# A change to a kernel

A Trainium2 kernel in Tile for eight cores. Each change is traced through the code before it is run; then its result is given, and at the end why.

## The inputs

From the reference program:

~~~python
kernel_name = 'mk_recurrent_d1_jaxref_r8_b968c3'
_drawn_inputs = setup_float32
def setup_float32(seed: int=0):
    np.random.seed(seed)
    _w = jnp.asarray
    def _L0_attn_setup():
        import jax, jax.numpy as jnp
        import numpy as np
        H, P, N, DM = (32, 64, 64, 128)
        DI = H * P
        TH = H * (N // 2)
        DPROJ = 2 * DI + 2 * N + H + TH + H
        def _rms(x, w, eps=1e-05):
            return x * jax.lax.rsqrt(jnp.mean(x * x, -1, keepdims=True) + eps) * w
        key = jax.random.key(0)
        ks = jax.random.split(key, 5)
        return {'u': jax.random.normal(ks[0], (2, 256, DM), jnp.float32), 'in_proj_w': jax.random.normal(ks[1], (DPROJ, DM), jnp.float32) * (1.0 / np.sqrt(DM)), 'dt_bias': jax.random.normal(ks[2], (H,), jnp.float32), 'A_log': jnp.log(jax.random.uniform(ks[3], (H,), jnp.float32, 1.0, 16.0)), 'D': jnp.ones((H,), jnp.float32), 'B_norm_w': jnp.ones((N,), jnp.float32), 'C_norm_w': jnp.ones((N,), jnp.float32), 'B_bias': jnp.ones((H, N), jnp.float32), 'C_bias': jnp.ones((H, N), jnp.float32), 'norm_w': jnp.ones((DI,), jnp.float32), 'out_proj_w': jax.random.normal(ks[4], (DM, DI), jnp.float32) * (1.0 / np.sqrt(DI))}
    _L0_attn_in = _L0_attn_setup()
    def _L0_ffn_setup():
        import jax, jax.numpy as jnp
        import numpy as np
        FP8_E4M3_MAX = 448.0
        def fake_quant_fp8(t):
            amax = jnp.max(jnp.abs(t))
            scale = FP8_E4M3_MAX / jnp.maximum(amax, 1e-12)
            q = (t * scale).astype(jnp.float8_e4m3fn).astype(jnp.float32)
            return q / scale
        key = jax.random.key(0)
        k1, k2, k3 = jax.random.split(key, 3)
        d_in, d_out = (128, 128)
        x = jax.random.normal(k1, (4, 1024, d_in), dtype=jnp.float32)
        weight = jax.random.normal(k2, (d_out, d_in), dtype=jnp.float32) * (1.0 / np.sqrt(d_in))
        bias = jax.random.normal(k3, (d_out,), dtype=jnp.float32) * 0.01
        return {'x': x, 'weight': weight, 'bias': bias}
    _L0_ffn_in = _L0_ffn_setup()
    _d = {'L0_attn_u': _L0_attn_in['u'], 'L0_attn_in_proj_w': _L0_attn_in['in_proj_w'], 'L0_attn_dt_bias': _L0_attn_in['dt_bias'], 'L0_attn_A_log': _L0_attn_in['A_log'], 'L0_attn_D': _L0_attn_in['D'], 'L0_attn_B_norm_w': _L0_attn_in['B_norm_w'], 'L0_attn_C_norm_w': _L0_attn_in['C_norm_w'], 'L0_attn_B_bias': _L0_attn_in['B_bias'], 'L0_attn_C_bias': _L0_attn_in['C_bias'], 'L0_attn_norm_w': _L0_attn_in['norm_w'], 'L0_attn_out_proj_w': _L0_attn_in['out_proj_w'], 'L0_ffn_weight': _L0_ffn_in['weight'], 'L0_ffn_bias': _L0_ffn_in['bias']}
    _x0 = _d['L0_attn_u']
    _d['L0_attn_u'] = jax.random.normal(jax.random.fold_in(jax.random.key(0), 1), (4, 1024, 128), dtype=_x0.dtype)
    del _x0
    return _d
def setup_float32(seed=0):
    import zlib
    import numpy as np
    out = dict(_drawn_inputs(seed))
    spreads = {'L0_attn_D': (1.0, 0.6),
     'L0_attn_B_norm_w': (1.0, 0.6),
     'L0_attn_C_norm_w': (1.0, 0.6),
     'L0_attn_B_bias': (1.0, 0.6),
     'L0_attn_C_bias': (1.0, 0.6),
     'L0_attn_norm_w': (1.0, 0.2)}
    factors = {'L0_ffn_bias': 8.0}
    for name, (base, spread) in spreads.items():
        noise = np.random.default_rng([zlib.crc32(name.encode()), seed]).standard_normal(out[name].shape)
        drawn = base * np.exp(spread * noise) if base else spread * noise
        out[name] = jnp.asarray(drawn.astype(out[name].dtype))
    for name, factor in factors.items():
        out[name] = (out[name] * factor).astype(out[name].dtype)
    return out
def setup_inputs():
    return {k: jnp.asarray(v).astype(jnp.bfloat16) for k, v in setup_float32(0).items()}
~~~

## The kernel

This version passes the check below. Parts that the changes do not touch are left out, as marked.

~~~python
from contextlib import ExitStack
import numpy as np
import ml_dtypes
from concourse import mybir
import concourse.bass as bass
F = mybir.dt.float32
H = mybir.dt.bfloat16
H16 = mybir.dt.float16
I32 = mybir.dt.int32
A = mybir.AluOpType
AF = mybir.ActivationFunctionType
X = mybir.AxisListType.X
NCH = 8
# ... lines 14 to 26 left out
def _tables():
    bf = ml_dtypes.bfloat16
# ... lines 29 to 42 left out
    tb = np.concatenate([eye, um, z.reshape(128, 512), np.tile(neg, (1, 4)), sel.reshape(128, 512)], 1).astype(bf)
# ... lines 44 to 55 left out
    return tb, tf, rl.reshape(128, 10 * 512).astype(bf)
def kernel(tc, ins, outs):
    nc = tc.nc
    V, S, G, T = nc.vector, nc.scalar, nc.gpsimd, nc.tensor
    u = ins["L0_attn_u"]
    W = ins["L0_attn_in_proj_w"]
    out = outs[0]
    tb_np, tf_np, rl_np = _tables()
    pid = nc.sync.partition_id()
# ... lines 65 to 78 stand in the diff
        SILU = "silu_and_others"
        Br = [kp.tile([128, 2, 2, 512], H, name=f"Br{g}") for g in range(4)]
        Cr = [kp.tile([128, 2, 2, 512], H, name=f"Cr{g}") for g in range(4)]
        base = {}
        right = ExitStack()
        early = ExitStack()
        order = ExitStack()
        with tc.sbuf_pool(name="ka", bufs=1) as ka:
            ka1 = early.enter_context(tc.sbuf_pool(name="ka1", bufs=1, side="right"))
            xt = kp.tile([128, 8, 128], H, name="xt")
            nc.sync.dma_start(out=xt[:], in_=u[bass.ds(bt, 1), :, :].rearrange("o (c p) d -> p (o c) d", p=128))
            tb = kp.tile([128, 1792], H, name="tb")
# ... lines 91 to 94 left out
            hpi = kp.tile([128, 1], F, name="hpi")
            G.memset(hpi[:], float(np.pi / 2))
            mg = kp.tile([128, 1], F, name="mg")
            G.memset(mg[:], MAGIC)
            epst = kp.tile([128, 1], F, name="epst")
            G.memset(epst[:], 1e-5)
            ones = kp.tile([128, 512], H, name="ones")
            G.memset(ones[:], 1.0)
# ... lines 103 to 108 left out
            bcw = kp.tile([128, 1], H, name="bcw")
# ... lines 110 to 123 left out
            wx = ka.tile([128, 8, 128], H, name="wx")
            nc.sync.dma_start(out=wx[:], in_=W[bass.ds(hg * 1024 + 2048, 1024), :].rearrange("(q p) d -> p q d", p=128))
            wz = ka.tile([128, 8, 128], H, name="wz")
            nc.sync.dma_start(out=wz[:], in_=W[bass.ds(hg * 1024, 1024), :].rearrange("(q p) d -> p q d", p=128))
            RL = kp.tile([128, 10 * 512], H, name="RL")
# ... lines 129 to 133 left out
            Db = kp.tile([128, 16], H, name="Db")
            G.dma_start(out=Db[:], in_=ins["L0_attn_D"][:].partition_broadcast(128))
            fb = kp.tile([128, 128], H, name="fb")
            G.dma_start(out=fb[:], in_=ins["L0_ffn_bias"][:].partition_broadcast(128))
# ... lines 138 to 141 left out
            order.enter_context(tc.manual_schedule(engines={mybir.EngineType.Activation}))
            S.preload_act_table_set(LNEXP)
            st = ka1.tile([128, 8, 6], F, name="st")
            mv = ka1.tile([128, 8, 2], F, name="mv")
            for c in range(NCH):
                V.bn_stats(st[:, c, :], xt[:, c, :])
            for c in range(NCH):
                V.bn_aggr(mv[:, c, :], st[:, c, :])
            rstd = kp.tile([128, 8], F, name="rstd")
            S.activation(rstd[:], mv[:, :, 1], AF.Ln, bias=epst[:, 0:1])
            S.activation(rstd[:], rstd[:], AF.Exp, scale=-0.5)
            nmr = kp.tile([128, 8], F, name="nmr")
            V.scalar_tensor_tensor(nmr[:], mv[:, :, 0], -1.0, rstd[:], op0=A.mult, op1=A.mult)
            xn = ka1.tile([128, 8, 128], H, name="xn")
            for c in range(NCH):
                if c % 2 == 0:
# ... lines 158 to 171 stand in the diff
            xnT = ka.tile([128, 1026], H, name="xnT")
            G.memset(xnT[:, 1024:1026], 0.0)
            for h in range(2):
                ps = bank16()
                for i in range(4):
                    T.transpose(ps[:, i * 128:i * 128 + 128], xn[:, 4 * h + i, :], eye)
# ... lines 178 to 180 left out
            for h in range(2):
                ps = bankq()
                for c in range(4 * h):
                    T.matmul(ps[:], lhsT=xn[:, c, :], rhs=ones[:], start=(c == 0), stop=False)
                for i in range(4):
                    T.matmul(ps[:, i * 128:512], lhsT=xn[:, 4 * h + i, :], rhs=UM[:, 0:512 - 128 * i],
                             start=(h == 0 and i == 0), stop=(i == 3))
                sl = slice(h * 512, h * 512 + 512)
                S.activation(chi[:, sl], ps[:], AF.Copy, scale=INV_2PI)
                V.scalar_tensor_tensor(clo[:, sl], ps[:], INV_2PI, chi[:, sl], op0=A.mult, op1=A.subtract)
            bcwf = ka.tile([128, 1], F, name="bcwf")
            G.tensor_copy(bcwf[:], bcw[:])
# ... lines 193 to 195 left out
            for h in range(2):
                ps = bank()
                pbc.append(ps)
                for i in range(4):
                    c = 4 * h + i
                    T.matmul(ps[:, i * 128:i * 128 + 128], lhsT=xnT[:, c * 128:c * 128 + 128], rhs=wbcT[:, 0:128], start=True, stop=True)
# ... lines 202 to 206 left out
            for h in range(2):
                V.tensor_tensor(Bn[:, 4 * h:4 * h + 4].rearrange("p c x n -> p (c x) n"),
                                pbc[h][:].rearrange("p (a n) -> p a n", n=64),
                                ms[:, 4 * h:4 * h + 4, :].rearrange("p a b -> p (a b)").unsqueeze(2).to_broadcast([128, 8, 64]), op=A.mult)
            bi2 = ka1.tile([8, 2, 4, 32], H, name="bi2")
            for v in range(2):
                G.tensor_copy(bi2[:, v], bia[:, :, v * 32:v * 32 + 32])
            bcol = kp.tile([128, 2, 8], F, name="bcol")
            ps = bank16()
            for v in range(2):
                T.transpose(ps[:, v * 8:v * 8 + 8], bi2[:, v].rearrange("p m j -> p (m j)"), tb[0:8, 0:8])
            V.tensor_copy(bcol[:].rearrange("p v a -> p (v a)"), ps[:, 0:16])
            BnT = ka.tile([128, 1024], H, name="BnT")
            for h in range(2):
                ps = bank16()
                for i in range(4):
                    T.transpose(ps[:, i * 128:i * 128 + 128], Bn[:, 4 * h + i].rearrange("p x n -> p (x n)"), eye)
                V.tensor_scalar(BnT[:, h * 512:h * 512 + 512], ps[:, 0:512], bcwf[:, 0:1], None, op0=A.mult)
            for x_ in range(2):
                for v in range(2):
                    base[x_, v] = kp.tile([128, 1024], H, name=f"base{x_}{v}")
            def base_half(h):
                for x_ in range(2):
                    for v in range(2):
                        ps = bank()
                        T.matmul(ps[:], lhsT=selr[:, (2 * x_ + v) * 128:(2 * x_ + v) * 128 + 128], rhs=BnT[:, h * 512:h * 512 + 512], start=True, stop=True)
                        (S.copy if h else V.tensor_copy)(base[x_, v][:, h * 512:h * 512 + 512], ps[:])
            early.close()
            kw, kw2, kt = (right.enter_context(tc.sbuf_pool(name=n_, bufs=b_, side="right", reuse_waits="tile")) for n_, b_ in (("kw", 1), ("kw2", 2), ("kt", 5)))
            trig, red, ecs = {}, {}, {}
            def reduce_angle(g, h):
                sl = slice(h * 512, h * 512 + 512)
                ps = bankq()
                T.matmul(ps[:], lhsT=wthT[:, g * 128:g * 128 + 128], rhs=chi[:, sl], start=True, stop=False)
# ... lines 241 to 249 stand in the diff
                f, fa = red[g, h]
                t = kt.tile([128, 2, 512], H, name="trig")
                S.activation(t[:, 1, :], f[:], AF.Sin, scale=-TWO_PI)
                S.activation(t[:, 0, :], fa[:], AF.Sin, scale=-TWO_PI, bias=hpi[:, 0:1])
                trig[g, h] = t
# ... lines 255 to 275 stand in the diff
                S.copy(ec[:], ps[:])
                G.tensor_tensor(Er[g][:, h], Cr[g][:, h], ec[:].unsqueeze(1).to_broadcast([128, 2, 512]), op=A.mult)
            def angles(h):
                reduce_angle(0, h)
                reduce_angle(1, h)
                S.preload_act_table_set(SILU)
                sincos(0, h)
                reduce_angle(2, h)
                sincos(1, h)
                reduce_angle(3, h)
                sincos(2, h)
                sincos(3, h)
# ... lines 288 to 297 stand in the diff
                for j in range(4):
                    for m in range(4):
                        T.matmul(pss[m][:].rearrange("p (g t) -> p g t", g=4)[:, :, 32 * j:32 * j + 32], lhsT=zsel[32 * m:32 * m + 32, j, :],
# ... lines 301 to 307 stand in the diff
            psD = bank("psD")
            psDv = psD[:].rearrange("p (c k h) -> p c k h", k=4, h=16)
            for c in range(NCH):
                for sft in range(2):
                    T.matmul(psD[:, c * 64 + sft * 32:c * 64 + sft * 32 + 32],
                             lhsT=xnT[:, c * 128 + sft:c * 128 + sft + 128], rhs=wbcT[:, 128:160], start=True, stop=True)
            pv = psD[:].rearrange("p (a k h) -> p a k h", k=2, h=16)
            dtv = ka.tile([128, 16, 16], F, name="dtv")
            V.tensor_tensor(dtv[:], pv[:, :, 0, :], dtb[:].unsqueeze(1).to_broadcast([128, 16, 16]), op=A.add)
            na = ka.tile([128, 16, 16], F, name="na")
            V.scalar_tensor_tensor(na[:], dtv[:], -1.0, dtv[:], op0=A.mult, op1=A.min)
# ... lines 319 to 331 stand in the diff
            S.activation(lamv, el[:], AF.Exp, scale=-1.0)
            a = ka.tile([128, 8, 16], F, name="a")
            V.tensor_tensor(a[:], sp[:, :, 0, :], negA[:].unsqueeze(1).to_broadcast([128, 8, 16]), op=A.mult)
            psC = bank("psC")
            av = a[:].rearrange("p c h -> p (c h)")
            T.matmul(psC[:, 0:128], lhsT=U32, rhs=av, start=True, stop=True)
            T.matmul(psC[:, 128:256], lhsT=ones32, rhs=av, start=True, stop=True)
            beta = ka.tile([128, 8, 16], F, name="beta")
            V.tensor_scalar(beta[:], lam[:, :, 1, :], -1.0, 1.0, op0=A.mult, op1=A.add)
            V.tensor_tensor(beta[:], beta[:], sp[:, :, 1, :], op=A.mult)
            gp = ka.tile([128, 8, 16], F, name="gp")
            V.tensor_tensor(gp[:], lam[:, :, 0, :], sp[:, :, 0, :], op=A.mult)
            V.tensor_tensor(gp[:], gp[:], beta[:], op=A.add)
            V.tensor_scalar(gp[:], gp[:], 1e-19, None, op0=A.max)
            S.activation(gp[:], gp[:], AF.Ln)
# ... lines 347 to 350 left out
            V.tensor_tensor(perm(pc[:, 1]), nat(gp[:].rearrange("p c h -> p (c h)")), perm(pc[:, 0]), op=A.subtract)
            wE = kp.tile([128, 128], F, name="wE")
            V.tensor_tensor(nat(wE[:]), nat(psC[:, 128:256]), perm(pc[:, 1]), op=A.add)
            S.activation(wE[:], wE[:], AF.Exp)
            ecA = kp.tile([128, 8, 16], H, name="ecA")
            S.activation(ecA[:].rearrange("p c h -> p (c h)"), psC[:, 0:128], AF.Exp)
            dec = kp.tile([128, 8, 4], F, name="dec")
            totv = psC[:, 128:256].rearrange("p (c g m) -> p c g m", c=8, g=4)
            for m in range(4):
                S.activation(dec[32 * m:32 * m + 32], totv[32 * m:32 * m + 32, :, :, m], AF.Exp)
# ... lines 361 to 363 left out
            V.tensor_tensor(pcf, pcf, pieces[0][:], op=A.subtract)
            V.tensor_copy(pieces[1][:], pcf)
            V.tensor_tensor(pieces[2][:], pcf, pieces[1][:], op=A.subtract)
            pT = ka.tile([128, 6, 128], H, name="pT")
            ps = bank16()
            for i in range(3):
                for j in range(2):
                    T.transpose(ps[:, (2 * i + j) * 128:(2 * i + j) * 128 + 128], pieces[i][:, j, :], eye)
# ... lines 372 to 379 left out
            G.tensor_copy(bcwf[:], bcw[:])
            xq = ka.tile([128, 1024], F, name="xq")
            for c in range(NCH):
                G.tensor_scalar(xq[:, c * 128:c * 128 + 128], xt[:, c, :], rstd[:, c:c + 1], nmr[:, c:c + 1], op0=A.mult, op1=A.add)
            am = ka.tile([128, 2], F, name="am")
            V.tensor_reduce(am[:, 0:1], xq[:], axis=X, op=A.max, apply_absolute_value=True)
            V.tensor_reduce(am[:, 1:2], wf[:], axis=X, op=A.max, apply_absolute_value=True)
            amall = ka.tile([128, 8, 2], F, name="amall")
            with tc.collective(replica_groups=[list(range(8))], shared_outs=[amall[:]], sems=1) as cc:
# ... lines 389 to 399 stand in the diff
            V.tensor_scalar(am3[:], am3[:], 1e-12, None, op0=A.max)
            dg = ka.tile([2, 2], F, name="dg")
            V.tensor_scalar(dg[:], eye32[0:2, 0:2], am3[:, 0:1], None, op0=A.mult)
            T.matmul(ps[:, 256:258], lhsT=ones32[0:2, :], rhs=dg[:], start=True, stop=True)
            sc = ka.tile([128, 2], F, name="sc")
            V.reciprocal(sc[:], ps[:, 256:258])
            V.tensor_scalar(sc[:], sc[:], 448.0, None, op0=A.mult)
            isc = ka.tile([128, 1], F, name="isc")
# ... lines 408 to 441 stand in the diff
            V.tensor_tensor(kk[:], bin_[:, 0, :], bin_[:, 1, :], op=A.mult)
            kc = ka.tile([16, 1], F, name="kc")
            V.tensor_reduce(kc[:], kk[:], axis=X, op=A.add)
            kd = ka.tile([16, 16], F, name="kd")
            V.tensor_scalar(kd[:], eye32[0:16, 0:16], kc[:, 0:1], None, op0=A.mult)
            sel = ka.tile([128, 16], H, name="sel")
            V.memset(sel[:], 0.0)
            V.memset(sel[0:32], 1.0)
            pbt = []
            for v in range(2):
# ... lines 452 to 458 stand in the diff
                T.matmul(o, lhsT=BnT[:, sl], rhs=kb[:], start=True, stop=False)
                for v in range(2):
                    T.matmul(o, lhsT=pbt[v][:, sl], rhs=sel[:], start=False, stop=False)
                T.matmul(o, lhsT=ones32[0:16, :], rhs=kd[:], start=False, stop=True)
# ... lines 463 to 469 stand in the diff
                for i in range(8):
                    ps = bankq()
                    T.matmul(ps[:], lhsT=wzT[:, i * 128:i * 128 + 128], rhs=xnT[:, sl], start=True, stop=True)
                    S.activation(sz[:, i % 2, i // 2, sl], ps[:], AF.Silu)
# ... lines 474 to 504 stand in the diff
            msg = kp.tile([128, 8, 130], H, name="msg")
            mall = kc1.tile([128, 8 * 4 * 130], H, name="mall")
            def slot(p):
                c0, n = piece[p]
                o = (c0 % 4) * 8 * 130
                return mall[:, o:o + n * 8 * 130]
# ... lines 511 to 513 left out
            def weights(c):
                xd = xds[c] = kc.tile([128, 16, 64], H, name="xd")
                G.tensor_tensor(xd[:], xs[:, c], dp[:, c].unsqueeze(2).to_broadcast([128, 16, 64]), op=A.mult)
                if c < NCH - 1:
                    xw = xws[c] = kc.tile([128, 16, 64], H, name="xw")
# ... lines 519 to 525 stand in the diff
                Bt = Bts[c] = kc.tile([128, 4, 2, 128], H, name="Bt")
                S.copy(Bt[:].rearrange("p g v n -> p (g v n)"), pt[:])
            def scores(c):
                h, hs = c // 4, slice((c % 4) * 128, (c % 4) * 128 + 128)
                Sb = [bankq("Sb") for m in range(4)]
                for g in range(4):
                    for v in range(2):
                        for m in range(4):
                            T.matmul(Sb[m][:, g * 128:g * 128 + 128], lhsT=Br[g][32 * m:32 * m + 32, h, v, hs],
                                     rhs=Cr[g][32 * m:32 * m + 32, h, v, hs], start=(v == 0), stop=(v == 1))
                Mts[c] = []
                for m in range(4):
                    mt = kc.tile([128, 512], H, name=f"mt{m}")
                    V.tensor_tensor(mt[:], Sb[m][:], Es[c][m][:], op=A.mult)
                    Mts[c].append(mt)
            def states(c):
                Bt, xw = Bts[c], xws[c]
                dH = bank("dH")
                for g in range(4):
                    for v in range(2):
                        for m in range(4):
                            T.matmul(dH[32 * m:32 * m + 32, (2 * g + v) * 64:(2 * g + v) * 64 + 64], lhsT=Bt[:, g, v, 32 * m:32 * m + 32],
                                     rhs=xw[:, 4 * g + m, :], start=True, stop=True, tile_position=(0, 32 * m))
                Hd[c] = kc.tile([128, 4, 128], H, name="Hd")
                dHv = dH[:].rearrange("p (g n) -> p g n", g=4)
                if c == 0:
                    V.tensor_copy(Hd[c][:], dHv)
                else:
                    tmp = kc1.tile([128, 4, 128], F, name="tmp")
                    G.tensor_tensor(tmp[:], Hd[c - 1][:], dec[:, c, :].unsqueeze(2).to_broadcast([128, 4, 128]), op=A.mult)
                    V.tensor_tensor(Hd[c][:], dHv, tmp[:], op=A.add)
                for e in range(2):
                    S.activation(Hb[(c + 1) % 2][:, :, e, :], Hd[c][:].rearrange("p g (v n) -> p (g v) n", v=2), AF.Copy, scale=half[:, e:e + 1])
            def outputs(c):
                h, hs = c // 4, slice((c % 4) * 128, (c % 4) * 128 + 128)
                sl = slice(c * 128, c * 128 + 128)
                yg = kc.tile([128, 2, 4, 128], H, name="yg")
                y2 = kc1.tile([128, 2, 4, 128], H, name="y2")
                ygs[c] = yg, y2
                Y = [bank("Y") for k in range(2)]
                for k in range(2):
                    for g in range(4):
                        T.matmul(Y[k][:, g * 128:g * 128 + 128], lhsT=xds[c][:, 4 * g + 2 * k:4 * g + 2 * k + 2, :].rearrange("p e n -> p (e n)"),
                                 rhs=eye, start=(g == 0), stop=False)
                if c > 0:
                    for g in range(4):
                        for v in range(2):
                            for k in range(2):
                                T.matmul(Y[k][:, g * 128:g * 128 + 128],
                                         lhsT=Hb[c % 2][64 * k:64 * k + 64, 2 * g + v].rearrange("p e n -> p (e n)"),
                                         rhs=Er[g][64 * k:64 * k + 64, h, v, hs], start=False, stop=False)
                for k in range(2):
                    for g in range(4):
                        for e in range(2):
                            T.matmul(Y[k][64 * e:64 * e + 64, g * 128:g * 128 + 128], lhsT=xs[:, c, 4 * g + 2 * k + e, :],
                                     rhs=Mts[c][2 * k + e][:, g * 128:g * 128 + 128], start=False, stop=(g == 3))
                    V.tensor_tensor(yg[:, k], Y[k][:].rearrange("p (m t) -> p m t", t=128), sz[:, k, :, sl], op=A.mult)
# ... lines 583 to 589 stand in the diff
                    T.matmul(PO[:, 128:129], lhsT=y2[:, i % 2, i // 2, :], rhs=ones[:, 0:1], start=False, stop=(i == 7))
                V.tensor_tensor(msg[:, c, 0:128], PO[:, 0:128], gt[:, c, :], op=A.mult)
                V.tensor_copy(msg[:, c, 128:129], PO[:, 128:129])
                V.tensor_tensor(msg[:, c, 129:130], PO[:, 128:129], msg[:, c, 128:129], op=A.subtract)
            def exchange(c, cc):
                p = next((p for p in range(4) if sum(piece[p]) == c + 1), None)
                if p is not None:
                    c0, n = piece[p]
                    cc.remote_dma_broadcast_einops(slot(p).rearrange("p (r f) -> p r f", r=8), msg[:, c0:c0 + n, :].rearrange("p c d -> p (c d)"),
                                                   remote_sem=cc.sems[p % 2], repeat="R p f -> S p R f")
                    cc.wait_inc(cc.sems[p % 2], 16, acquire=[slot(p)])
                    last = p == 3
                    E_ = V if last else G
                    xb = kc1.tile([128, 4, n, 128], H, name="xb", tag="xb", padded_shape=[128, 4, 3, 128])
                    for b in range(4):
                        nc.sync.dma_start(out=xb[:, b], in_=u[b, 128 * c0:128 * (c0 + n), :].rearrange("(j q) d -> q j d", q=128))
                    mv_ = slot(p).rearrange("p (b e c d) -> p b e c d", b=4, e=2, c=n)
                    rt = kc1.tile([128, 4, n], F, name=f"rt{n}")
                    r2 = kc1.tile([128, 4, n, 2], F, name=f"r2{n}")
                    V.tensor_tensor(r2[:], mv_[:, :, 0, :, 128:130], mv_[:, :, 1, :, 128:130], op=A.add)
                    V.tensor_tensor(rt[:], r2[:, :, :, 0], r2[:, :, :, 1], op=A.add)
                    S.activation(rt[:], rt[:], AF.Ln, scale=1.0 / 2048.0, bias=epst[:, 0:1])
                    S.activation(rt[:], rt[:], AF.Exp, scale=-0.5)
                    ob = kc1.tile([128, 4, n, 128], H, name="ob", tag="ob", padded_shape=[128, 4, 3, 128])
                    E_.tensor_tensor(ob[:], mv_[:, :, 0, :, 0:128], mv_[:, :, 1, :, 0:128], op=A.add)
                    if last:
                        for b in range(4):
                            V.scalar_tensor_tensor(ob[:, b, 0, :], ob[:, b, 0, :], rt[:, b, 0:1], xb[:, b, 0, :], op0=A.mult, op1=A.add)
                    else:
                        for b in range(4):
                            for j in range(n):
                                S.activation(ob[:, b, j, :], ob[:, b, j, :], AF.Copy, scale=rt[:, b, j:j + 1])
                        G.tensor_tensor(ob[:], ob[:], xb[:], op=A.add)
                    for b in range(4):
                        nc.sync.dma_start(out=out[b, 128 * c0:128 * (c0 + n), :].rearrange("(j q) d -> q j d", q=128), in_=ob[:, b])
            with tc.manual_schedule(engines={pe}):
                weights(0)
                b_token_major(0)
# ... lines 628 to 653 stand in the diff
~~~

## The check

Each version is built for the chip and then run in the instruction-level simulator with its race detector on. The run must end, and the outputs must be finite and agree with the reference within bounds. A version can fail by a data race, a semaphore race, a deadlock, NaN or inf, wrong values, a read of memory that it has not written, or a refusal by the build. The simulator fills memory that was never written with NaN and refuses most reads of bytes that still belong to an earlier tile. Tile gives a tile its slot at its first write; tiles of one tag take their slots in the order in which the code first writes them, while other ready work may be reordered; a deadlock over slots is found when the kernel is built.

## Change 1, to the kernel above

~~~diff
--- before.py
+++ after.py
@@ -65,14 +65,20 @@
     hg = pid % 2
     bt = pid // 2
     with tc.sbuf_pool(name="k", bufs=1) as kp, \
-            tc.sbuf_pool(name="kE", bufs=12) as kE, \
+            tc.sbuf_pool(name="kE", bufs=8) as kE, \
+            tc.sbuf_pool(name="kA", bufs=8) as kA, \
             tc.tile_pool(name="dr", bufs=1, space=bass.MemoryType.DRAM) as dr, \
-            tc.psum_pool(name="pg", bufs=4) as pg, \
+            tc.psum_pool(name="pg", bufs=3) as pg, \
+            tc.psum_pool(name="pf", bufs=1) as pf, \
             tc.psum_pool(name="pq", bufs=4) as pq:
         def bank(name="bk"):
             return pg.tile([128, 512], F, name=name, tag="bk")
         def bank16():
             return pg.tile([128, 1024], H, name="bk16", tag="bk")
+        def bankf():
+            return pf.tile([128, 512], F, name="bf", tag="bf")
+        def bankf16():
+            return pf.tile([128, 1024], H, name="bf16", tag="bf")
         def bankq(name="bq"):
             return pq.tile([128, 512], F, name=name, tag="Sb")
         LNEXP = "natural_log_exp_and_others"
@@ -158,14 +164,14 @@
                     V.tensor_scalar(xn[:, c, :], xt[:, c, :], rstd[:, c:c + 1], nmr[:, c:c + 1], op0=A.mult, op1=A.add)
                 else:
                     S.activation(xn[:, c, :], xt[:, c, :], AF.Identity, scale=rstd[:, c:c + 1], bias=nmr[:, c:c + 1])
-            def wT(name, src_list, cols):
+            def wT(name, src_list, cols, bank16=bank16, copy=None):
                 dst = ka.tile([128, cols], H, name=name, tag="tmp1" if name == "xqT" else name)
                 ps = bank16()
                 o = 0
                 for s_, n in src_list:
                     T.transpose(ps[:, o:o + n], s_, tb[0:n, 0:n])
                     o += n
-                V.tensor_copy(dst[:], ps[:, 0:cols])
+                (copy or V.tensor_copy)(dst[:], ps[:, 0:cols])
                 return dst
             wbcT = wT("wbcT", [(wsm[:, 0, :], 128), (wsm[0:32, 1, :], 32)], 160)
             wthT = wT("wthT", [(wth[:, i, :], 128) for i in range(4)], 512)
@@ -241,9 +247,9 @@
                 T.matmul(ps[:], lhsT=wthT[:, g * 128:g * 128 + 128], rhs=clo[:, sl], start=False, stop=True)
                 rr = kw2.tile([128, 512], F, name="rr")
                 S.activation(rr[:], ps[:], AF.Identity, bias=mg[:, 0:1])
-                f = kw2.tile([128, 512], H16, name="f")
+                f = kA.tile([128, 512], H16, name="f", tag="Ec")
                 V.scalar_tensor_tensor(f[:], rr[:], MAGIC, ps[:], op0=A.subtract, op1=A.subtract)
-                fa = kw2.tile([128, 512], H16, name="fa")
+                fa = kA.tile([128, 512], H16, name="fa", tag="Ec")
                 V.tensor_scalar(fa[:].bitcast(mybir.dt.int16), f[:].bitcast(mybir.dt.int16), 0x7FFF, None, op0=A.bitwise_and)
                 red[g, h] = f, fa
             def sincos(g, h):
@@ -255,21 +261,28 @@
             def rope(g, h):
                 sl = slice(h * 512, h * 512 + 512)
                 t = trig[g, h]
-                for x_, dstp in ((0, Br), (1, Cr)):
-                    vb = kw2.tile([128, 2, 512], H, name=f"vb{x_}")
+                vb, t2 = {}, {}
+                for x_ in range(2):
+                    vb[x_] = kw2.tile([128, 2, 512], H, name=f"vb{x_}")
+                    t2[x_] = kw2.tile([128, 2, 512], H, name=f"t2{x_}")
+                for v in (1, 0):
+                    V.tensor_scalar(vb[0][:, v, :], base[0, v][:, sl], bcol[:, v, g:g + 1], None, op0=A.add)
+                G.tensor_tensor(t2[0][:, 0, :], vb[0][:, 1, :], t[:, 1, :], op=A.mult)
+                for v in range(2):
+                    V.tensor_scalar(vb[1][:, v, :], base[1, v][:, sl], bcol[:, v, 4 + g:5 + g], None, op0=A.add)
+                V.tensor_tensor(t2[0][:, 1, :], vb[0][:, 1, :], t[:, 0, :], op=A.mult)
+                for x_, dstp in ((1, Cr), (0, Br)):
+                    d = dstp[g][:, h]
+                    V.tensor_tensor(d, vb[x_][:, 0, :].unsqueeze(1).to_broadcast([128, 2, 512]), t[:], op=A.mult)
+                    if x_ == 1:
+                        for v in range(2):
+                            V.tensor_tensor(t2[1][:, v, :], vb[1][:, 1, :], t[:, 1 - v, :], op=A.mult)
                     for v in range(2):
-                        V.tensor_scalar(vb[:, v, :], base[x_, v][:, sl], bcol[:, v, x_ * 4 + g:x_ * 4 + g + 1], None, op0=A.add)
-                    t2 = kw2.tile([128, 2, 512], H, name="t2")
-                    d = dstp[g][:, h]
-                    for v in range(2):
-                        (G if x_ == 0 else V).tensor_tensor(t2[:, v, :], vb[:, 1, :], t[:, 1 - v, :], op=A.mult)
-                    V.tensor_tensor(d, vb[:, 0, :].unsqueeze(1).to_broadcast([128, 2, 512]), t[:], op=A.mult)
-                    for v in range(2):
-                        V.tensor_tensor(d[:, v, :], d[:, v, :], t2[:, v, :], op=A.add if v else A.subtract)
-            def decayed(g, h):
+                        V.tensor_tensor(d[:, v, :], d[:, v, :], t2[x_][:, v, :], op=A.add if v else A.subtract)
+            def decayed(g, h, kw, kw2):
                 ecx = kw.tile([128, 4, 4, 32], H, name="ecx")
                 G.tensor_copy(ecx[:], ecA[:, 4 * h:4 * h + 4, 4 * g:4 * g + 4].unsqueeze(3).to_broadcast([128, 4, 4, 32]))
-                ps = bank()
+                ps = bankq()
                 for i in range(4):
                     T.matmul(ps[:, i * 128:i * 128 + 128], lhsT=ecx[:, i].rearrange("p m j -> p (m j)"), rhs=eye, start=True, stop=True)
                 ec = kw2.tile([128, 512], H, name="ec")
@@ -288,10 +301,11 @@
             Er = [kp.tile([128, 2, 2, 512], H, name=f"Er{g}") for g in range(4)]
             angles(0)
             base_half(0)
-            wxT = wT("wxT", [(wx[:, i, :], 128) for i in range(8)], 1024)
+            wzT = wT("wzT", [(wz[:, i, :], 128) for i in range(8)], 1024, copy=S.copy)
+            wxT = wT("wxT", [(wx[:, i, :], 128) for i in range(8)], 1024, copy=S.copy)
             S.preload_act_table_set(LNEXP)
             Es = {}
-            def decay(c, pool=None):
+            def decay(c):
                 pss = [bankq() for m in range(4)]
                 for m in range(4):
                     T.matmul(pss[m][:], lhsT=L[32 * m:32 * m + 18, c * 128:c * 128 + 128], rhs=R[32 * m:32 * m + 18, c * 512:c * 512 + 512], start=True, stop=False)
@@ -301,7 +315,7 @@
                                  rhs=neg[32 * m:32 * m + 32], start=False, stop=(j == 3))
                 Ec = []
                 for m in range(4):
-                    e_ = (pool or kE).tile([128, 512], H, name="Ec", tag="Ec")
+                    e_ = (kA if c & 2 else kE).tile([128, 512], H, name="Ec", tag="Ec")
                     S.activation(e_[:], pss[m][:], AF.Exp)
                     Ec.append(e_)
                 Es[c] = Ec
@@ -319,13 +333,12 @@
             S.activation(na[:], na[:], AF.Exp)
             el = ka.tile([128, 16, 16], F, name="el")
             S.activation(el[:], pv[:, :, 1, :], AF.Exp, scale=-1.0)
-            l1 = ka.tile([128, 16, 16], F, name="l1")
-            S.activation(l1[:], na[:], AF.Ln, bias=1.0)
+            S.activation(na[:], na[:], AF.Ln, bias=1.0)
             negA = ka.tile([128, 16], F, name="negA")
             S.activation(negA[:], alg[:], AF.Exp)
             V.tensor_scalar(negA[:], negA[:], -1.0, None, op0=A.mult)
             sp = ka.tile([128, 8, 2, 16], F, name="sp")
-            V.scalar_tensor_tensor(sp[:].rearrange("p c k h -> p (c k) h"), dtv[:], 0.0, l1[:], op0=A.max, op1=A.add)
+            V.scalar_tensor_tensor(sp[:].rearrange("p c k h -> p (c k) h"), dtv[:], 0.0, na[:], op0=A.max, op1=A.add)
             lam = ka.tile([128, 8, 2, 16], F, name="lam")
             lamv = lam[:].rearrange("p c k h -> p (c k) h")
             S.activation(el[:], el[:], AF.Ln, bias=1.0)
@@ -389,11 +402,9 @@
                 cc.remote_dma_broadcast_einops(amall[:], am[:], remote_sem=cc.sems[0], repeat="R p f -> S p R f")
                 cc.wait_inc(cc.sems[0], 16, acquire=[amall[:]])
             base_half(1)
-            for g in range(4):
-                rope(g, 0)
             am2 = ka.tile([128, 2], F, name="am2")
             V.tensor_reduce(am2[:], amall[:].rearrange("p r f -> p f r"), axis=X, op=A.max)
-            ps = bank()
+            ps = bankf()
             T.transpose(ps[0:2, 0:128], am2[:], eye32)
             am3 = ka.tile([2, 1], F, name="am3")
             V.tensor_reduce(am3[:], ps[0:2, 0:128], axis=X, op=A.max)
@@ -408,34 +419,54 @@
             V.tensor_tensor(isc[:], sc[:, 0:1], sc[:, 1:2], op=A.mult)
             V.reciprocal(isc[:], isc[:])
             def quant(dst, src, scale, n):
-                t = ka.tile([128, n], F, name="qt")
+                t = ka.tile([128, n], F, name="qt", tag="qt")
                 E_ = G if n == 512 else V
-                E_.tensor_scalar(t[:], src, scale, None, op0=A.mult)
-                ex = ka.tile([128, n], F, name="qe")
+                if n == 512:
+                    S.activation(t[:], src, AF.Copy, scale=scale)
+                else:
+                    V.tensor_scalar(t[:], src, scale, None, op0=A.mult)
+                ex = ka.tile([128, n], F, name="qe", tag="qe")
                 V.tensor_scalar(ex[:].bitcast(I32), t[:].bitcast(I32), 0x7F800000, None, op0=A.bitwise_and)
-                E_.tensor_scalar(ex[:], ex[:], float(2.0 ** -6), float(1.5 * 2 ** 20), op0=A.max, op1=A.mult)
+                V.tensor_scalar(ex[:], ex[:], float(2.0 ** -6), float(1.5 * 2 ** 20), op0=A.max, op1=A.mult)
                 E_.tensor_tensor(t[:], t[:], ex[:], op=A.add)
                 E_.tensor_tensor(dst, t[:], ex[:], op=A.subtract)
             wq = ka.tile([128, 128], H, name="wq")
             quant(wq[:], wf[:], sc[:, 1:2], 128)
-            wqT = wT("wqT", [(wq[:], 128)], 128)
+            wqT = wT("wqT", [(wq[:], 128)], 128, bankf16)
             xqb = ka.tile([128, 1024], H, name="xqb", tag="tmp0")
             for h in range(2):
                 quant(xqb[:, h * 512:h * 512 + 512], xq[:, h * 512:h * 512 + 512], sc[:, 0:1], 512)
-            xqT = wT("xqT", [(xqb[:, i * 128:i * 128 + 128], 128) for i in range(8)], 1024)
+            xqT = wT("xqT", [(xqb[:, i * 128:i * 128 + 128], 128) for i in range(8)], 1024, bankf16)
             xs = kp.tile([128, 8, 16, 64], H, name="xs")
             def xchunk(c):
                 for i in range(2):
                     ps = bank()
                     T.matmul(ps[:], lhsT=xnT[:, c * 128:c * 128 + 128], rhs=wxT[:, i * 512:i * 512 + 512], start=True, stop=True)
                     S.copy(xs[:, c, 8 * i:8 * i + 8, :].rearrange("p h q -> p (h q)"), ps[:])
-            for c in range(5):
+            for c in range(6):
                 xchunk(c)
-            for c in range(3):
+            for c in range(2):
                 decay(c)
-                xchunk(c + 5)
+                xchunk(c + 6)
+            for g in range(4):
+                rope(g, 0)
+                decayed(g, 0, kw, kw2)
+            gt = kp.tile([128, 8, 128], H, name="gt")
+            for h in range(2):
+                ps = bankf()
+                for i in range(4):
+                    c = 4 * h + i
+                    T.matmul(ps[:, i * 128:i * 128 + 128], lhsT=xqT[:, c * 128:c * 128 + 128], rhs=wqT[:], start=True, stop=True)
+                pre = ka.tile([128, 4, 128], F, name="pre", tag="qt")
+                V.scalar_tensor_tensor(pre[:], ps[:].rearrange("p (c d) -> p c d", d=128), isc[:, 0:1],
+                                       fb[:].unsqueeze(1).to_broadcast([128, 4, 128]), op0=A.mult, op1=A.add)
+                eg = ka.tile([128, 4, 128], F, name="eg", tag="qe")
+                S.activation(eg[:], pre[:], AF.Exp, scale=-1.0)
+                S.activation(eg[:], eg[:], AF.Ln, bias=1.0)
+                S.activation(eg[:], eg[:], AF.Exp, scale=-1.0)
+                G.tensor_tensor(gt[:, 4 * h:4 * h + 4, :], pre[:], eg[:], op=A.mult)
             kb = ka.tile([128, 16], H, name="kb")
-            ps = bank16()
+            ps = bankf16()
             T.transpose(ps[:, 0:16], bin_[:].rearrange("h x n -> h (x n)"), tb[0:16, 0:16])
             V.tensor_copy(kb[:], ps[:, 0:16])
             kk = ka.tile([16, 64], F, name="kk")
@@ -452,7 +483,7 @@
                 t_ = ka.tile([128, 1024], H, name=f"pb{v}", tag=f"tmp{v}")
                 G.tensor_tensor(t_[:], base[0, v][:], base[1, v][:], op=A.mult)
                 pbt.append(t_)
-            psB = bank("psB")
+            psB = bankf()
             for c in range(NCH):
                 o = psB[:, c * 16:c * 16 + 16]
                 sl = slice(c * 128, c * 128 + 128)
@@ -463,7 +494,6 @@
             dp = kp.tile([128, 8, 16], F, name="dp")
             V.tensor_tensor(dp[:].rearrange("p c h -> p (c h)"), beta[:].rearrange("p c h -> p (c h)"), psB[:, 0:128], op=A.mult)
             V.tensor_tensor(dp[:], Db[:].unsqueeze(1).to_broadcast([128, 8, 16]), dp[:], op=A.subtract)
-            wzT = wT("wzT", [(wz[:, i, :], 128) for i in range(8)], 1024)
             sz = kp.tile([128, 2, 4, 1024], H, name="sz")
             def zhalf(h):
                 sl = slice(h * 512, h * 512 + 512)
@@ -474,31 +504,22 @@
             angles(1)
             zhalf(0)
             zhalf(1)
-            gt = kp.tile([128, 8, 128], H, name="gt")
-            for h in range(2):
-                ps = bank()
-                for i in range(4):
-                    c = 4 * h + i
-                    T.matmul(ps[:, i * 128:i * 128 + 128], lhsT=xqT[:, c * 128:c * 128 + 128], rhs=wqT[:], start=True, stop=True)
-                pre = ka.tile([128, 4, 128], F, name="pre")
-                V.scalar_tensor_tensor(pre[:], ps[:].rearrange("p (c d) -> p c d", d=128), isc[:, 0:1],
-                                       fb[:].unsqueeze(1).to_broadcast([128, 4, 128]), op0=A.mult, op1=A.add)
-                S.activation(gt[:, 4 * h:4 * h + 4, :], pre[:], AF.Silu)
             S.preload_act_table_set(LNEXP)
+            decay(2)
+            decay(3)
             order.close()
             for g in range(4):
                 rope(g, 1)
+            right.close()
             nw = ka.tile([128, 8], F, name="nw")
-            ps = bank16()
+            ps = bankf16()
             T.transpose(ps[:, 0:8], nwn[:], tb[0:8, 0:8])
             V.tensor_copy(nw[:], ps[:, 0:8])
             woT = kp.tile([128, 8, 128], H, name="woT")
-            ps = bank16()
+            ps = bankf16()
             for i in range(8):
                 T.transpose(ps[:, i * 128:i * 128 + 128], wo[:, i * 128:i * 128 + 128], eye)
             V.tensor_tensor(woT[:], ps[:].rearrange("p (q d) -> p q d", d=128), nw[:].unsqueeze(2).to_broadcast([128, 8, 128]), op=A.mult)
-            for g in range(4):
-                decayed(g, 0)
         with tc.sbuf_pool(name="kc", bufs=2, reuse_waits="tile") as kc, tc.sbuf_pool(name="kc1", bufs=1, reuse_waits="tile") as kc1:
             Hb = [kc1.tile([128, 8, 2, 64], H, name=f"Hb{i}") for i in range(2)]
             piece = [(0, 2), (2, 2), (4, 3), (7, 1)]
@@ -519,7 +540,7 @@
                     V.tensor_tensor(xw[:], xs[:, c], wE[:, c * 16:c * 16 + 16].unsqueeze(2).to_broadcast([128, 16, 64]), op=A.mult)
             def b_token_major(c):
                 h, hs = c // 4, slice((c % 4) * 128, (c % 4) * 128 + 128)
-                pt = bank16()
+                pt = bankf16()
                 for g in range(4):
                     for v in range(2):
                         T.transpose(pt[:, (2 * g + v) * 128:(2 * g + v) * 128 + 128], Br[g][:, h, v, hs], eye)
@@ -583,7 +604,7 @@
                     S.activation(y2[:, k], yg[:, k], AF.Square)
             def project(c):
                 yg, y2 = ygs[c]
-                PO = bank("PO")
+                PO = bankf()
                 for i in range(8):
                     T.matmul(PO[:, 0:128], lhsT=yg[:, i % 2, i // 2, :], rhs=woT[:, i, :], start=(i == 0), stop=False)
                 for i in range(8):
@@ -628,26 +649,30 @@
                 scores(0)
                 weights(1)
                 b_token_major(1)
-                for half_ in range(2):
-                    with tc.collective(replica_groups=[list(range(8))], shared_outs=[mall[:]], sems=2) as cc:
-                        for c in range(4 * half_, 4 * half_ + 4):
-                            if c + 1 < NCH:
-                                scores(c + 1)
-                            if c % 4 > 0:
-                                project(c - 1)
-                                exchange(c - 1, cc)
-                            if c + 1 < NCH:
-                                states(c)
-                            outputs(c)
-                            if c + 2 < NCH:
-                                weights(c + 2)
-                            if c + 2 < NCH - 1:
-                                b_token_major(c + 2)
-                            if c == 2:
-                                for g in range(4):
-                                    decayed(g, 1)
-                            if c + 3 < NCH:
-                                decay(c + 3)
-                        project(4 * half_ + 3)
-                        exchange(4 * half_ + 3, cc)
+                cc = None
+                block = ExitStack()
+                for c in range(NCH):
+                    if c + 1 < NCH:
+                        scores(c + 1)
+                    if c > 0:
+                        project(c - 1)
+                        exchange(c - 1, cc)
+                    if c % 4 == 0:
+                        block.close()
+                        cc = block.enter_context(tc.collective(replica_groups=[list(range(8))], shared_outs=[mall[:]], sems=2))
+                    if c + 1 < NCH:
+                        states(c)
+                    outputs(c)
+                    if c + 2 < NCH:
+                        weights(c + 2)
+                    if c + 2 < NCH - 1:
+                        b_token_major(c + 2)
+                    if c == 0:
+                        for g in range(4):
+                            decayed(g, 1, kc1, kc)
+                    if c < 4:
+                        decay(c + 4)
+                project(7)
+                exchange(7, cc)
+                block.close()
         right.close()
~~~

### Trace

1. The diff, in order.
 - Pools: `kE` 12→8 buffers, new `kA` with 8, `pg` 4→3, new `pf` with one bank and makers `bankf`/`bankf16`.
 - `wT`: a bank maker and a copy function as parameters.
 - `reduce_angle`: `f`, `fa` move from `kw2` to `kA`, tag "Ec".
 - `rope`: reordered, with tiles `vb0`, `vb1`, `t20`, `t21`.
 - `decayed`: takes its pools, and its PSUM tile becomes `bankq`.
 - `wzT` built earlier; `wzT`, `wxT` copied by ACT.
 - `decay`: `kA` if `c & 2`, else `kE`.
 - `l1` folded into `na`.
 - `rope(g, 0)` and the amax PSUM tile move; `quant` gets tags "qt"/"qe" and an ACT multiply.
 - `gt` moves earlier and becomes exp/ln/exp.
 - `kb`, `psB`, `nw`, `woT`, `pt`, `PO` use `pf`.
 - `decay(2)`, `decay(3)` before the main loop; `right.close()` earlier.
 - Main loop: scores before project, collectives through `block`.

2. PSUM banks: 3 + 1 + 4 = 8, each tile 2 KiB (512 fp32 or 1024 bf16). The Trainium skill gives 8 banks of 2 KiB per partition, so the set fits exactly.

3. Is `pg` with 3 enough? `pbc` holds two until `Bn` is formed; the later `bank16` tiles are each emptied by one copy. `psD` and `psC` together hold two; `psD` ends at `dtv` and `el`, and the `pT` tile is the third. In the loop `states` takes one `dH` and `outputs` takes two `Y`: three. The next `dH` is first written after the previous one was read by `V.tensor_tensor(Hd[c][:], dHv, tmp[:], op=A.add)`. No point needs four among the printed tiles.

4. Is the single `pf` slot a deadlock? Chain in code order: amax tile, `wqT`, `xqT`, `gt` twice, `kb`, `psB`, `nw`, `woT`, `pt(0)`, `pt(1)`, then `pt` and `PO`. The amax tile's last reader is `V.reciprocal(sc[:], ps[:, 256:258])`, ahead of `wqT`. `psB` needs `kb`, already copied out, and `pbt[1]` in slot "tmp1", held by `xqT`. The readers of `xqT` are the `gt` matmuls, which precede `psB` in the same chain. At c=1: `PO(0)` is read into `msg`, then `pt(3)`. Every tenant finishes on work written before the next tenant.

5. The "Ec" slots of `kA`. `angles(0)` makes 4 × 2 = 8 tiles, all read by `sincos(…, 0)`. `angles(1)` takes the same 8 and `sincos(…, 1)` ends them. `decay(2)`, `decay(3)` come afterwards: 8. `decay(6)` at c=2 needs the slots of `Es[2]`, read by `scores(2)` at c=1; `decay(7)` at c=3 needs `Es[3]`, read by `scores(3)` at c=2. `kE`: `decay(0)`, `decay(1)` fill 8; `decay(4)` at c=0 follows `scores(0)`, and `decay(5)` at c=1 follows `scores(1)`. Does `fa`, which reads `f`, need a ninth slot? No: four pairs are 8. Both tile kinds are 1024 bytes.

6. `rope`. The old product was `t2[v] = vb[1] * t[1 - v]`. New x=0: `t2[0][:, 0, :]` takes `t[:, 1, :]` on GpSimd and `t2[0][:, 1, :]` takes `t[:, 0, :]` on VectorE; x=1 loops with `1 - v`. Biases: `g` for B, `4 + g` for C, as `x_ * 4 + g`. `vb[0][:, 1, :]` is written first (`for v in (1, 0)`), before its reader. All are in SBUF, so GpSimd is allowed. The values match.

7. `trig` has 5 buffers. `rope(0..3, 0)` stands before `angles(1)`, which needs 4 more; the four old ones are finished by earlier code.

8. `decayed(g, 0, kw, kw2)` inside the ACT-ordered section: it reads `ecA`, written by the earlier `S.activation(ecA…, psC[:, 0:128], AF.Exp)`, and `Cr[g][:, 0]` from `rope(g, 0)` just above. Could ACT block itself on `S.copy(ec[:], ps[:])`? Its inputs come from `ecA`, `ecx` on GpSimd and a PE matmul, none waiting on later ACT work. `decayed(g, 1, kc1, kc)` runs at c=0, and `Er[…, h=1]` is first read at c=4.

9. `right.close()` now precedes the loop. Users of `kw`, `kw2`, `kt` after it: `decayed(g, 1)` is given `kc1` and `kc`. `rope(g, 1)` is above the close. The final `right.close()` finds an empty stack.

10. ACT arithmetic. `na` becomes ln(1+exp(−|x|)) in place, and `sp` reads `na`. `quant` for n=512: `AF.Copy, scale=scale` with a [128,1] pointer is the same fp32 multiply; max and mult move to VectorE, and the two `tensor_tensor` stay in order. `gt`: exp(−ln(1+exp(−pre))) is sigmoid, times `pre`: SiLU. `pre` is a unit-scale projection plus a small bias, so exp(−pre) stays finite. The set `LNEXP` holds both exp and ln, and was loaded before `decay(0)`.

11. Tags "qt" and "qe": the 128- and 512-wide tiles and `pre`/`eg` (2048 bytes each). `pre(h=0)` follows the last `quant`; `pre(h=1)` waits for the GpSimd multiply that ends `pre(h=0)` and `eg`. No cycle.

12. `wzT`: `wz` was loaded long before; `zhalf` reads it later under the same name. `S.copy` reads PSUM and writes SBUF, which ScalarE may do.

13. The loop. Pieces end at c+1 = 2, 4, 7, 8. `exchange(1)` at c=2 and `exchange(3)` at c=4 come before `block.close()` at c=4, so they use the first collective, `sems[0]` and `sems[1]`, 16 each. `exchange(6)` at c=7 and `exchange(7)` after the loop use the second. Does an exchange meet a closed or missing `cc`? At c=1 `cc` was set at c=0; at c=4 the call precedes the switch. Does piece 2 overwrite piece 0 in `mall` too soon? Piece 2 lies in the second collective, which declares `shared_outs=[mall[:]]` and opens after the readers of pieces 0 and 1 are written, the same split as before.

14. Rotating tiles with the new order: `scores(c+1)` takes the `mt` slots of `Mts[c-1]`, read by `outputs(c-1)`; `project(c-1)` still precedes `outputs(c)`, which needs the single `y2`. `Bt(2)` at c=0 follows `states(0)`. `bankq` at c=0 serves `scores(1)`, four `decayed` tiles, then `decay(4)`, each emptied in turn.

15. Space in the first phase: `kE`+`kA` +4 KiB, `t2` +4, `f`/`fa` −4, `l1` −1, `pre` −2: about +1 KiB. Later, +7 KiB against the right-hand pools freed. The total cannot be formed, since lines are left out.

16. No fault stands. The riskiest new access is the shared `kA` slots; `decay(2)` written after `angles(1)` closes it, with the one-bank `pf` chain next, closed by its code order. A small doubt over space remains. The forecast is a pass.

Verdict before the run: it passes the check (chance of passing: 82 in 100).

### Result

The version passed the check.

## Why change 1 passed

A near version deadlocked:

~~~text
concourse.bass_interp.DeadlockException: Deadlock detected!
Tile pb1_825 (needed by I-826, InstTensorTensor from kernel.py::470) is waiting for a slot of tag 'tmp1' of pool 'ka' (bufs=1); all of that tag's slots are held by xqT_574.
Tile bf_864 (needed by I-865, InstMatmult from kernel.py::488) is waiting for a slot of tag 'bf' (without tag= or offset=, a tile's tag is its name) of pool 'pf' (bufs=1); all of that tag's slots are held by bf_827.
Tile vb0_1088 (needed by I-1092, InstTensorScalarPtr from kernel.py::269) is waiting for a slot of tag 'vb0' (without tag= or offset=, a tile's tag is its name) of pool 'kw2' (bufs=2); all of that tag's slots are held by vb0_1052, vb0_1070.
[cut]
~~~

From that version to this one:

~~~diff
--- before.py
+++ after.py
@@ -452,4 +452,18 @@
                 rope(g, 0)
                 decayed(g, 0, kw, kw2)
+            gt = kp.tile([128, 8, 128], H, name="gt")
+            for h in range(2):
+                ps = bankf()
+                for i in range(4):
+                    c = 4 * h + i
+                    T.matmul(ps[:, i * 128:i * 128 + 128], lhsT=xqT[:, c * 128:c * 128 + 128], rhs=wqT[:], start=True, stop=True)
+                pre = ka.tile([128, 4, 128], F, name="pre", tag="qt")
+                V.scalar_tensor_tensor(pre[:], ps[:].rearrange("p (c d) -> p c d", d=128), isc[:, 0:1],
+                                       fb[:].unsqueeze(1).to_broadcast([128, 4, 128]), op0=A.mult, op1=A.add)
+                eg = ka.tile([128, 4, 128], F, name="eg", tag="qe")
+                S.activation(eg[:], pre[:], AF.Exp, scale=-1.0)
+                S.activation(eg[:], eg[:], AF.Ln, bias=1.0)
+                S.activation(eg[:], eg[:], AF.Exp, scale=-1.0)
+                G.tensor_tensor(gt[:, 4 * h:4 * h + 4, :], pre[:], eg[:], op=A.mult)
             kb = ka.tile([128, 16], H, name="kb")
             ps = bankf16()
@@ -481,18 +495,4 @@
             V.tensor_tensor(dp[:].rearrange("p c h -> p (c h)"), beta[:].rearrange("p c h -> p (c h)"), psB[:, 0:128], op=A.mult)
             V.tensor_tensor(dp[:], Db[:].unsqueeze(1).to_broadcast([128, 8, 16]), dp[:], op=A.subtract)
-            gt = kp.tile([128, 8, 128], H, name="gt")
-            for h in range(2):
-                ps = bankf()
-                for i in range(4):
-                    c = 4 * h + i
-                    T.matmul(ps[:, i * 128:i * 128 + 128], lhsT=xqT[:, c * 128:c * 128 + 128], rhs=wqT[:], start=True, stop=True)
-                pre = ka.tile([128, 4, 128], F, name="pre", tag="qt")
-                V.scalar_tensor_tensor(pre[:], ps[:].rearrange("p (c d) -> p c d", d=128), isc[:, 0:1],
-                                       fb[:].unsqueeze(1).to_broadcast([128, 4, 128]), op0=A.mult, op1=A.add)
-                eg = ka.tile([128, 4, 128], F, name="eg", tag="qe")
-                S.activation(eg[:], pre[:], AF.Exp, scale=-1.0)
-                S.activation(eg[:], eg[:], AF.Ln, bias=1.0)
-                S.activation(eg[:], eg[:], AF.Exp, scale=-1.0)
-                G.tensor_tensor(gt[:, 4 * h:4 * h + 4, :], pre[:], eg[:], op=A.mult)
             sz = kp.tile([128, 2, 4, 1024], H, name="sz")
             def zhalf(h):
~~~

The one-slot pool `pf` is where this could most easily have broken. `psB = bankf()` cannot be completed without the matmuls with `lhsT=pbt[v][:, sl]`. `pbt[1]` has `tag=f"tmp{v}"`, so it needs the only "tmp1" slot of `ka`, held by `xqT` until its readers, the `gt` matmuls, have run. Those matmuls write `bankf()` tiles too. The `gt` loop stands before `psB`, so both tiles take and leave the slot first, `xqT` is released, and `pbt[1]` then `psB` can follow.

The near version put the loop after `dp`, hence after `psB`. Its message shows the cycle: `pb1_825` waits for 'tmp1', held by `xqT_574`; `bf_864`, needed by the matmul I-865 (the `gt` matmul), waits for 'bf', held by `bf_827`, which by position is `psB`. `psB` in turn needs `pb1_825`. The waiting `vb0_1088` is likely downstream.

The deciding rule, that tiles of one tag are first written in code order and a slot frees only after its tenant's readers, comes from the builder; the message shows the held slots. In the kernel before the change, `psB` and the `gt` tiles drew on `pg` with four buffers: `pbt[1]` waited on `xqT` for "tmp1" there too, but the `gt` tiles could take other banks while `psB` held its own.

On a chip. No chip run of this version is shown, and a pass in the simulator leaves that open.

The trace in hindsight. The forecast was right. Step 4 decided it: it follows "tmp1" from `xqT` to `pbt[1]` and sets the `gt` matmuls before `psB`, the very order the near version lacks. Recounted: 8 "Ec" tiles per `angles` call, 3 `pg` tiles in the loop, 3 + 1 + 4 banks, pieces ending at 2, 4, 7 and 8, and +1 and +7 KiB all agree. The result settles the doubt over space in steps 15 and 16, which rested on left-out lines. Step 13 leaned on the collective ordering the two uses of `mall`; the simulator accepted it. Step 16 ranked the `kA` slots above the `pf` chain, while the near run failed on the chain.

To carry over. When several PSUM tiles are moved into a pool with one buffer, follow each tenant's inputs back through every other one-slot tag. A tenant must not need a slot whose holder is freed only by a later tenant of the same one-slot tag.
